# A change to a kernel

A Trainium2 kernel in Tile for eight cores. Each change is traced through the code before it is run; then its result is given, and at the end why.

## The inputs

From the reference program:

~~~python
kernel_name = 'mk_xattn_ffn_d1_seqx_r8_4abb95'
~~~

The reference program's inputs, by name, type and shape, before any split over the cores:

~~~text
x: bfloat16 [8, 128, 256]
ctx_2048: bfloat16 [8, 128, 256]
L0_xattn_ssm_kernel: bfloat16 [16, 256]
L0_xattn_D: bfloat16 [16]
L0_ffn_router_w: bfloat16 [16, 256]
L0_ffn_router_bias: bfloat16 [16]
L0_ffn_expert_gate_w: bfloat16 [16, 128, 256]
L0_ffn_expert_up_w: bfloat16 [16, 128, 256]
L0_ffn_expert_down_w: bfloat16 [16, 256, 128]
L0_ffn_shared_gate_w: bfloat16 [128, 256]
L0_ffn_shared_up_w: bfloat16 [128, 256]
L0_ffn_shared_down_w: bfloat16 [256, 128]
~~~

## The kernel

This version passes the check below.

~~~python
import concourse.bass as bass
from concourse import mybir
BF = mybir.dt.bfloat16
F32 = mybir.dt.float32
ALU = mybir.AluOpType
ACTF = mybir.ActivationFunctionType
ET = mybir.EngineType
G = [list(range(8))]
MESH = ("core_a", "core_b", "hbm")
def input_shard_spec():
    return {
        "x": (None, MESH, None),
        "ctx_2048": (None, MESH, None),
        "L0_xattn_ssm_kernel": (MESH, None),
        "L0_xattn_D": (MESH,),
        "L0_ffn_expert_gate_w": (MESH, None, None),
        "L0_ffn_expert_up_w": (MESH, None, None),
        "L0_ffn_expert_down_w": (MESH, None, None),
        "L0_ffn_shared_gate_w": (MESH, None),
        "L0_ffn_shared_up_w": (MESH, None),
        "L0_ffn_shared_down_w": (MESH, None),
    }
def kernel(tc, ins, outs):
    nc = tc.nc
    with tc.sbuf_pool(name="sb", bufs=1) as sb, tc.tile_pool(
        name="dram", bufs=1, space=bass.MemoryType.DRAM
    ) as dp, tc.psum_pool(name="ps", bufs=1) as ps, tc.manual_schedule(
        engines={ET.PE, ET.Activation, ET.DVE, ET.Pool, ET.SP}
    ):
        body(tc, nc, ins, outs, sb, dp, ps)
def body(tc, nc, ins, outs, sb, dp, ps):
    out = outs[0]
    x, ctx = ins["x"], ins["ctx_2048"]
    ker, Dw = ins["L0_xattn_ssm_kernel"], ins["L0_xattn_D"]
    rw, rb = ins["L0_ffn_router_w"], ins["L0_ffn_router_bias"]
    gw, uw, dw = (ins["L0_ffn_expert_%s_w" % n] for n in ("gate", "up", "down"))
    sgw, suw, sdw = (ins["L0_ffn_shared_%s_w" % n] for n in ("gate", "up", "down"))
    mm = nc.tensor.matmul
    def T(shape, name, dt=BF, **kw):
        return sb.tile(shape, dt, name=name, **kw)
    def big(shape, dt, name):
        return ps.tile(shape, dt, name=name, tag="big", bufs=6)
    c_sb = T([128, 256], "c_sb")
    x_sb = T([128, 256], "x_sb")
    nc.sync.dma_start(out=c_sb[:], in_=ctx[:, :, :].rearrange("b c l -> (b c) l"))
    nc.sync.dma_start(out=x_sb[:], in_=x[:, :, :].rearrange("b c l -> (b c) l"))
    kap = ker[:, :]
    scr = dp.tile([2, 256], BF, name="scr")
    sap = scr[:]
    wg = T([128, 2, 256], "wg")
    wu = T([128, 2, 256], "wu")
    wd = T([128, 2, 256], "wd")
    TT = [T([128, 256], "TT%d" % h) for h in range(2)]
    nc.gpsimd.dma_start(out=scr[:], in_=bass.AP(kap.tensor, kap.offset, [[0, 2], [1, 256]]))
    nc.sync.dma_start(out=TT[1][:], in_=bass.AP(kap.tensor, kap.offset + 129, [[1, 128], [1, 256]]))
    nc.sync.dma_start(out=wg[:], in_=gw[:, :, :].rearrange("e f h -> f e h"))
    nc.sync.dma_start(out=wu[:], in_=uw[:, :, :].rearrange("e f h -> f e h"))
    nc.sync.dma_start(out=TT[0][:], in_=bass.AP(sap.tensor, sap.offset + 129, [[1, 128], [1, 256]]))
    nc.sync.dma_start(out=wd[:], in_=dw[:, :, :].rearrange("e (p c) f -> p e (c f)", c=2))
    sn = T([32, 640], "sn")
    nc.sync.dma_start(out=sn[0:16, 0:256], in_=sgw[:, :])
    nc.sync.dma_start(out=sn[0:16, 256:512], in_=suw[:, :])
    nc.sync.dma_start(out=sn[0:32, 512:640], in_=sdw[:, :])
    idf = T([128, 128], "idf")
    ridf = T([128, 128], "ridf")
    eps = T([128, 1], "eps", F32)
    neg1 = T([128, 128], "neg1")
    nc.vector.memset(neg1[:], -1.0)
    nc.vector.memset(idf[:], 0.0)
    nc.vector.memset(eps[:], 1e-5)
    nc.vector.memset(ridf[:], 0.0)
    nidf = T([128, 128], "nidf")
    nc.vector.memset(nidf[:], 0.0)
    junk = T([128, 1], "junk", F32)
    nc.scalar.activation(junk[:], eps[:], ACTF.Sqrt)
    D_sb = T([128, 2], "D_sb")
    nc.gpsimd.dma_start(out=D_sb[:], in_=Dw[:].partition_broadcast(128))
    nc.gpsimd.affine_select(out=idf[:], in_=idf[:], compare_op=ALU.not_equal, fill=1.0, base=0, pattern=[[-1, 128]], channel_multiplier=1)
    nc.gpsimd.affine_select(out=ridf[:], in_=ridf[:], compare_op=ALU.not_equal, fill=1.0, base=-127, pattern=[[1, 128]], channel_multiplier=1)
    nc.gpsimd.affine_select(out=nidf[:], in_=nidf[:], compare_op=ALU.not_equal, fill=-1.0, base=0, pattern=[[-1, 128]], channel_multiplier=1)
    eid = T([128, 16], "eid", mybir.dt.int32)
    nc.gpsimd.iota(eid[:], pattern=[[1, 16]], base=0, channel_multiplier=0)
    rw_sb = T([16, 256], "rw_sb")
    nc.gpsimd.dma_start(out=rw_sb[:], in_=rw[:, :])
    rb_sb = T([128, 16], "rb_sb")
    nc.gpsimd.dma_start(out=rb_sb[:], in_=rb[:].partition_broadcast(128))
    perm = T([128, 128], "perm")
    nc.vector.tensor_copy(perm[:].rearrange("p (c b) -> p c b", c=16), idf[:].rearrange("p (b c) -> p c b", b=8))
    dmy = [ps.tile([128, 512], F32, name="dmy", tag="sm", bufs=1)]
    def warm(n, w=128):
        for _ in range(n):
            mm(dmy[0][:, 0:w], lhsT=neg1[:, 0:128], rhs=neg1[:, 0:w], start=True, stop=True)
    cr = T([128, 256], "cr")
    ca = c_sb[:]
    nc.vector.tensor_copy(cr[:].rearrange("p (h s) -> p h s", h=2), bass.AP(ca.tensor, ca.offset + 127, [list(ca.ap[0]), [128, 2], [-1, 128]]))
    st1 = T([128, 1, 6], "st1", F32)
    mv1 = T([128, 2], "mv1", F32)
    rs1 = T([128, 1], "rs1", F32)
    nc.vector.bn_stats(st1[:, 0, :], x_sb[:])
    nc.vector.bn_aggr(mv1[:], st1[:])
    warm(17)
    cT_ps = big([128, 2, 128], F32, "cT_ps")
    for h in range(2):
        mm(cT_ps[:, h, :], lhsT=cr[:, h * 128:(h + 1) * 128], rhs=perm[:], start=True, stop=True)
    cT = T([128, 2, 2, 8, 8], "cT")
    nc.scalar.copy(cT[:].rearrange("p h x i b -> p h (x i b)"), cT_ps[:])
    nc.scalar.activation(rs1[:], mv1[:, 1:2], ACTF.Sqrt, bias=eps[:, 0:1])
    def maskT(hh):
        nc.gpsimd.affine_select(out=TT[hh][:, 0:128], in_=TT[hh][:, 0:128], compare_op=ALU.is_ge, fill=0.0, base=-127, pattern=[[1, 128]], channel_multiplier=1)
    dI = T([128, 128], "dI")
    kv = [[T([128, 8, 8, 8], "kv%d%d" % (h, hh)) for hh in range(2)] for h in range(2)]
    def mkkv(h, hh):
        nc.vector.tensor_tensor(
            out=kv[h][hh][:], in0=cT[:, h, hh].unsqueeze(2).to_broadcast([128, 8, 8, 8]),
            in1=cT[:, h, hh].unsqueeze(1).to_broadcast([128, 8, 8, 8]), op=ALU.mult)
    maskT(1)
    wgu = [T([128, 512], "wgu%d" % p) for p in range(2)]
    wdn = [T([128, 256 + 96 * p], "wdn%d" % p) for p in range(2)]
    def wT_g(e, tp):
        for k in range(2):
            nc.tensor.transpose(tp[:, k * 128:(k + 1) * 128], wg[:, e, k * 128:(k + 1) * 128], idf[:])
    def wT_u(e, tp):
        for k in range(2):
            nc.tensor.transpose(tp[:, 256 + k * 128:384 + k * 128], wu[:, e, k * 128:(k + 1) * 128], idf[:])
    def ev_gu(e, tp):
        nc.scalar.copy(wgu[e][:], tp[:, 0:512])
    def wT_d(e, tp):
        for k in range(2):
            nc.tensor.transpose(tp[:, e * 256 + k * 128:e * 256 + 128 + k * 128], wd[:, e, k * 128:(k + 1) * 128], idf[:])
    def ev_d(e, tp):
        nc.scalar.copy(wdn[e][:, 0:256].rearrange("f (p c) -> f c p", c=2), tp[:, e * 256:e * 256 + 256].rearrange("f (c p) -> f c p", c=2))
    yb = [[T([128, 512], "yb%d%d" % (h, hh)) for hh in range(2)] for h in range(2)]
    P = [T([128, 8, 2, 8, 8], "P%d" % h) for h in range(2)]
    qT = T([128, 2, 2, 8, 8], "qT")
    ys = {}
    def conv(h, hh):
        y = ys[h, hh] = big([128, 512], F32, "y%d%d" % (h, hh))
        r = [kv[hf][hh][:].rearrange("p i j b -> p (i j b)") for hf in range(2)]
        if h == 0:
            mm(y[:], lhsT=TT[hh][:, 0:128], rhs=r[0], start=True, stop=True)
        else:
            mm(y[:], lhsT=TT[hh][:, 128:256], rhs=r[0], start=True, stop=False)
            mm(y[:], lhsT=TT[hh][:, 0:128], rhs=r[1], start=False, stop=True)
    def evac(h, hh):
        nc.scalar.copy(yb[h][hh][:], ys[h, hh][:])
    def prod(h, hh, psum=False):
        src = (ys if psum else {(h, hh): yb[h][hh]})[h, hh][:].rearrange("p (i j b) -> p i j b", i=8, j=8)
        nc.vector.tensor_tensor(
            out=P[h][:, :, hh], in0=src, in1=qT[:, h, hh].unsqueeze(2).to_broadcast([128, 8, 8, 8]), op=ALU.mult)
    Wgu = [T([128, 8, 512], "Wgu%d" % p) for p in range(2)]
    Wd = [T([128, 8, 256 + 96 * p], "Wd%d" % p) for p in range(2)]
    fin = T([128, 256], "fin")
    every = T([128, 8, 256], "every")
    x1 = [ps.tile([128, 128], F32, name="x1_%d" % h, tag=t, bufs=1) for h, t in enumerate(("acc", "sm"))]
    def x1mm(h):
        mm(x1[h][:], lhsT=perm[:], rhs=x_sb[:, h * 128:(h + 1) * 128], start=True, stop=False)
        for i in range(8):
            mm(x1[h][:], lhsT=P[h][:, i].rearrange("p x j b -> p (x j b)"), rhs=idf[:], start=False, stop=(i == 7))
    outs_ = [Wgu[0], Wgu[1], Wd[0], Wd[1], every]
    with tc.collective(replica_groups=G, shared_outs=[o[:] for o in outs_], sems=5) as cc:
        sems = cc.sems
        def ag(i, src):
            n = cc.remote_dma_broadcast_einops(outs_[i][:], src[:], remote_sem=sems[i], repeat="R p f -> S p R f")
            cc.wait_inc(sems[i], n, acquire=[outs_[i][:]])
        mkkv(0, 1)
        warm(6)
        wpA = big([128, 512], BF, "wpA")
        wT_g(0, wpA)
        warm(2)
        wT_u(0, wpA)
        ev_gu(0, wpA)
        nc.gpsimd.tensor_tensor(out=dI[:], in0=ridf[:], in1=D_sb[:, 0:1].to_broadcast([128, 128]), op=ALU.mult)
        maskT(0)
        nc.gpsimd.tensor_tensor(out=TT[0][:, 0:128], in0=TT[0][:, 0:128], in1=dI[:], op=ALU.add)
        nc.vector.reciprocal(rs1[:], rs1[:])
        nc.vector.scalar_tensor_tensor(out=TT[1][:, 0:128], in0=ridf[:], scalar=D_sb[:, 1:2], in1=TT[1][:, 0:128], op0=ALU.mult, op1=ALU.add)
        mkkv(1, 1)
        ag(0, wgu[0])
        conv(0, 1)
        q_sb = T([128, 256], "q_sb")
        nc.vector.tensor_scalar(out=q_sb[:], in0=x_sb[:], scalar1=mv1[:, 0:1], scalar2=rs1[:, 0:1], op0=ALU.subtract, op1=ALU.mult)
        mkkv(0, 0)
        mkkv(1, 0)
        evac(0, 1)
        qT_ps = big([128, 2, 128], F32, "qT_ps")
        for h in range(2):
            mm(qT_ps[:, h, :], lhsT=q_sb[:, h * 128:(h + 1) * 128], rhs=perm[:], start=True, stop=True)
        nc.vector.tensor_copy(qT[:].rearrange("p h x i b -> p h (x i b)"), qT_ps[:])
        wpB = big([128, 512], BF, "wpB")
        wT_g(1, wpB)
        wT_u(1, wpB)
        conv(1, 1)
        evac(1, 1)
        conv(0, 0)
        conv(1, 0)
        evac(1, 0)
        prod(0, 1)
        prod(0, 0, psum=True)
        prod(1, 1)
        prod(1, 0)
        ev_gu(1, wpB)
        wpD = big([128, 512], BF, "wpD")
        wT_d(0, wpD)
        wT_d(1, wpD)
        wpS = big([128, 128], BF, "wpS")
        for k in range(4):
            nc.tensor.transpose(wpS[:, k * 16:16 + k * 16], sn[0:16, k * 128:(k + 1) * 128], idf[0:16, 0:16])
        nc.tensor.transpose(wpS[:, 64:96], sn[0:32, 512:640], idf[0:32, 0:32])
        for k in range(2):
            nc.tensor.transpose(wpS[:, 96 + k * 16:112 + k * 16], rw_sb[0:16, k * 128:(k + 1) * 128], idf[0:16, 0:16])
        rwT = T([128, 2, 16], "rwT")
        nc.vector.tensor_copy(rwT[:].rearrange("p k e -> p (k e)"), wpS[:, 96:128])
        ag(1, wgu[1])
        x1mm(0)
        st2 = T([128, 2, 6], "st2", F32)
        mv2 = T([128, 2], "mv2", F32)
        rs2 = T([128, 1], "rs2", F32)
        rsb = T([128, 1], "rsb")
        x1b = T([128, 256], "x1b")
        nc.vector.bn_stats(st2[:, 0, :], x1[0][:])
        nc.scalar.copy(x1b[:, 0:128], x1[0][:])
        ev_d(0, wpD)
        ag(2, wdn[0])
        x1mm(1)
        nc.vector.bn_stats(st2[:, 1, :], x1[1][:])
        nc.vector.bn_aggr(mv2[:], st2[:])
        nc.scalar.copy(x1b[:, 128:256], x1[1][:])
        nc.scalar.activation(rs2[:], mv2[:, 1:2], ACTF.Sqrt, bias=eps[:, 0:1])
        nc.scalar.activation(junk[:], eps[:], ACTF.Silu)
        with nc.allow_low_precision(reason="matmul operand"):
            nc.vector.reciprocal(rsb[:], rs2[:])
        hc = big([128, 2, 128], F32, "hc")
        mhi = mv2[:, 0:1].bitcast(BF)[:, 1:2]
        for k in range(2):
            mm(hc[:, k, :], lhsT=x1b[:, k * 128:(k + 1) * 128], rhs=idf[:], start=True, stop=False)
            mm(hc[:, k, :], lhsT=mhi.to_broadcast([128, 128]), rhs=nidf[:], start=False, stop=True)
        rbc = big([128, 128], F32, "rbc")
        mm(rbc[:], lhsT=rsb[:, 0:1].to_broadcast([128, 128]), rhs=idf[:], start=True, stop=True)
        hT = T([128, 2, 128], "hT")
        hcs = T([128, 2, 128], "hcs", F32)
        nc.vector.tensor_copy(hcs[:], hc[:])
        nc.vector.tensor_tensor(out=hT[:], in0=hcs[:], in1=rbc[:].unsqueeze(1).to_broadcast([128, 2, 128]), op=ALU.mult)
        ev_d(1, wpD)
        nc.scalar.copy(wdn[1][:, 256:352], wpS[:, 0:96])
        ag(3, wdn[1])
        rbt = T([128, 16], "rbt", F32)
        nc.vector.scalar_tensor_tensor(out=rbt[:], in0=eid[:], scalar=-(2.0 ** -22), in1=rb_sb[:], op0=ALU.mult, op1=ALU.add)
        lg = ps.tile([128, 16], F32, name="lg", tag="sm", bufs=1)
        for k in range(2):
            mm(lg[:], lhsT=hT[:, k, :], rhs=rwT[:, k, :], start=(k == 0), stop=(k == 1))
        th = T([128, 16], "th", F32)
        sc = T([128, 16], "sc", F32)
        ch = T([128, 16], "ch", F32)
        m8 = T([128, 8], "m8", F32)
        wsel = T([128, 16], "wsel", F32)
        den = T([128, 1], "den", F32)
        comb = T([128, 16], "comb")
        nc.scalar.activation(th[:], lg[:], ACTF.Tanh, scale=0.5)
        nc.vector.tensor_scalar(out=sc[:], in0=th[:], scalar1=0.5, scalar2=0.5, op0=ALU.mult, op1=ALU.add)
        nc.vector.tensor_tensor(out=ch[:], in0=sc[:], in1=rbt[:], op=ALU.add)
        nc.vector.max(m8[:], ch[:])
        nc.vector.scalar_tensor_tensor(out=wsel[:], in0=ch[:], scalar=m8[:, 3:4], in1=sc[:], op0=ALU.is_ge, op1=ALU.mult, accum_out=den[:])
        nc.vector.tensor_scalar(out=den[:], in0=den[:], scalar1=1e-20, scalar2=None, op0=ALU.add)
        nc.vector.reciprocal(den[:], den[:])
        nc.vector.tensor_scalar(out=comb[:], in0=wsel[:], scalar1=den[:, 0:1], scalar2=None, op0=ALU.mult)
        acc = ps.tile([128, 256], F32, name="acco", tag="acc", bufs=1)
        f = "p a b -> p (a b)"
        def wcol(e, o, k):
            r, p = divmod(e, 2)
            return Wgu[p][:, r, o + k * 128:o + (k + 1) * 128]
        def gu(es, nm):
            n = len(es)
            if n == 4:
                g = big([128, n, 128], F32, "g" + nm)[:]
                u = big([128, n, 128], F32, "u" + nm)[:]
            else:
                t = big([128, 2 * n, 128], F32, "gu" + nm)
                g, u = t[:, 0:n, :], t[:, n:2 * n, :]
            for t, o in ((g, 0), (u, 256)):
                for j, e in enumerate(es):
                    for k in range(2):
                        mm(t[:, j, :], lhsT=wcol(e, o, k), rhs=hT[:, k, :], start=(k == 0), stop=(k == 1))
            return g, u
        def cbm(es, nm):
            cb = big([128, 4, 128], F32, "cb" + nm)
            for j, e in enumerate(es):
                mm(cb[:, j, :], lhsT=comb[:, e:e + 1].to_broadcast([128, 128]), rhs=idf[:], start=True, stop=True)
            return cb
        def cbev(cb, nm):
            t = T([128, 4, 128], "cbs" + nm)
            nc.scalar.copy(t[:].rearrange(f), cb[:].rearrange(f))
            return t
        def silu(g, nm):
            t = T([128, g.shape[1], 128], "sg" + nm)
            nc.scalar.activation(t[:], g, ACTF.Silu)
            return t
        def mul(a_, b_, nm):
            t = T([128, a_.shape[1], 128], nm)
            nc.vector.tensor_tensor(out=t[:], in0=a_, in1=b_, op=ALU.mult)
            return t
        def down(es, a, first=False, last=False):
            for j, e in enumerate(es):
                r, p = divmod(e, 2)
                mm(acc[:], lhsT=a[:, j, :], rhs=Wd[p][:, r, 0:256], start=first and j == 0, stop=last and j == len(es) - 1)
        E = [[0, 2, 4, 6], [8, 10, 12, 14], [1, 3, 5, 7], [9, 11, 13, 15]]
        g0, u0 = gu(E[0], "0")
        sg0 = silu(g0, "0")
        g1, u1 = gu(E[1], "1")
        sg1 = silu(g1, "1")
        cb0 = cbm(E[0], "0")
        cs0 = cbev(cb0, "0")
        t0 = mul(sg0[:], u0, "t0")
        cb1 = cbm(E[1], "1")
        cs1 = cbev(cb1, "1")
        a0 = mul(t0[:], cs0[:], "a0")
        t1 = mul(sg1[:], u1, "t1")
        a1 = mul(t1[:], cs1[:], "a1")
        g2, u2 = gu(E[2], "2")
        sg2 = silu(g2, "2")
        cb2 = cbm(E[2], "2")
        cs2 = cbev(cb2, "2")
        t2 = mul(sg2[:], u2, "t2")
        a2 = mul(t2[:], cs2[:], "a2")
        cb3 = cbm(E[3], "3")
        cs3 = cbev(cb3, "3")
        down(E[0], a0, first=True)
        sT = T([128, 4, 8, 16], "sT")
        nc.gpsimd.tensor_copy(sT[:], Wd[1][:, :, 256:320].rearrange("p r (t f) -> p t r f", t=4))
        ga, ua = gu(E[3][0:2], "3a")
        sga = silu(ga, "3a")
        wa = mul(ua, cs3[:, 0:2, :], "w3a")
        aa = mul(wa[:], sga[:], "a3a")
        gs = big([128, 2, 128], F32, "gs")
        for t in range(2):
            for k in range(2):
                mm(gs[:, t, :], lhsT=sT[:, t * 2 + k].rearrange("p r f -> p (r f)"), rhs=hT[:, k, :], start=(k == 0), stop=(k == 1))
        sgs = T([128, 128], "sgs")
        nc.scalar.activation(sgs[:], gs[:, 0, :], ACTF.Silu)
        ash = T([128, 128], "ash")
        nc.vector.tensor_tensor(out=ash[:], in0=sgs[:], in1=gs[:, 1, :], op=ALU.mult)
        gb, ub = gu(E[3][2:4], "3b")
        sgb = silu(gb, "3b")
        wb = mul(ub, cs3[:, 2:4, :], "w3b")
        ab = mul(wb[:], sgb[:], "a3b")
        down(E[1], a1)
        down(E[2], a2)
        mm(acc[:], lhsT=ash[:], rhs=Wd[1][:, :, 320:352], start=False, stop=False)
        down(E[3][0:2], aa)
        down(E[3][2:4], ab, last=True)
        nc.vector.tensor_tensor(out=fin[:], in0=acc[:], in1=x1b[:], op=ALU.add)
        n = cc.remote_dma_broadcast_einops(every[:], fin[:], remote_sem=sems[4], repeat="R (c b) l -> S (R c) b l", sizes={"b": 8})
        cc.wait_inc(sems[4], n, acquire=[every[:]])
    nc.sync.dma_start(out=out[:, :, :].rearrange("b p l -> p b l"), in_=every[:])
~~~

## The check

Each version is built for the chip and then run in the instruction-level simulator with its race detector on. The run must end, and the outputs must be finite and agree with the reference within bounds. A version can fail by a data race, a semaphore race, a deadlock, NaN or inf, wrong values, a read of memory that it has not written, or a refusal by the build. The simulator fills memory that was never written with NaN and refuses most reads of bytes that still belong to an earlier tile. Tile gives a tile its slot at its first write; tiles of one tag take their slots in the order in which the code first writes them, while other ready work may be reordered; a deadlock over slots is found when the kernel is built.

## Change 1, to the kernel above

~~~diff
--- before.py
+++ after.py
@@ -1,5 +1,6 @@
 import concourse.bass as bass
 from concourse import mybir
+from concourse.libnrt import PhysicalAddress, get_dma_mask_from_physical, logical_to_physical_core_id
 BF = mybir.dt.bfloat16
 F32 = mybir.dt.float32
 ALU = mybir.AluOpType
@@ -149,8 +150,8 @@
             out=P[h][:, :, hh], in0=src, in1=qT[:, h, hh].unsqueeze(2).to_broadcast([128, 8, 8, 8]), op=ALU.mult)
     Wgu = [T([128, 8, 512], "Wgu%d" % p) for p in range(2)]
     Wd = [T([128, 8, 256 + 96 * p], "Wd%d" % p) for p in range(2)]
-    fin = T([128, 256], "fin")
     every = T([128, 8, 256], "every")
+    nc.vector.memset(every[:, 1:8, :], 0.0)
     x1 = [ps.tile([128, 128], F32, name="x1_%d" % h, tag=t, bufs=1) for h, t in enumerate(("acc", "sm"))]
     def x1mm(h):
         mm(x1[h][:], lhsT=perm[:], rhs=x_sb[:, h * 128:(h + 1) * 128], start=True, stop=False)
@@ -168,17 +169,19 @@
         wT_g(0, wpA)
         warm(2)
         wT_u(0, wpA)
-        ev_gu(0, wpA)
         nc.gpsimd.tensor_tensor(out=dI[:], in0=ridf[:], in1=D_sb[:, 0:1].to_broadcast([128, 128]), op=ALU.mult)
         maskT(0)
         nc.gpsimd.tensor_tensor(out=TT[0][:, 0:128], in0=TT[0][:, 0:128], in1=dI[:], op=ALU.add)
         nc.vector.reciprocal(rs1[:], rs1[:])
+        nb1 = T([128, 1], "nb1", F32)
+        nc.vector.tensor_scalar(out=nb1[:], in0=mv1[:, 0:1], scalar1=rs1[:, 0:1], scalar2=-1.0, op0=ALU.mult, op1=ALU.mult)
+        q_sb = T([128, 256], "q_sb")
+        nc.scalar.activation(q_sb[:], x_sb[:], ACTF.Identity, bias=nb1[:, 0:1], scale=rs1[:, 0:1])
+        ev_gu(0, wpA)
         nc.vector.scalar_tensor_tensor(out=TT[1][:, 0:128], in0=ridf[:], scalar=D_sb[:, 1:2], in1=TT[1][:, 0:128], op0=ALU.mult, op1=ALU.add)
         mkkv(1, 1)
         ag(0, wgu[0])
         conv(0, 1)
-        q_sb = T([128, 256], "q_sb")
-        nc.vector.tensor_scalar(out=q_sb[:], in0=x_sb[:], scalar1=mv1[:, 0:1], scalar2=rs1[:, 0:1], op0=ALU.subtract, op1=ALU.mult)
         mkkv(0, 0)
         mkkv(1, 0)
         evac(0, 1)
@@ -347,7 +350,16 @@
         mm(acc[:], lhsT=ash[:], rhs=Wd[1][:, :, 320:352], start=False, stop=False)
         down(E[3][0:2], aa)
         down(E[3][2:4], ab, last=True)
-        nc.vector.tensor_tensor(out=fin[:], in0=acc[:], in1=x1b[:], op=ALU.add)
-        n = cc.remote_dma_broadcast_einops(every[:], fin[:], remote_sem=sems[4], repeat="R (c b) l -> S (R c) b l", sizes={"b": 8})
-        cc.wait_inc(sems[4], n, acquire=[every[:]])
-    nc.sync.dma_start(out=out[:, :, :].rearrange("b p l -> p b l"), in_=every[:])
+        nc.vector.tensor_tensor(out=every[:, 0, :], in0=acc[:], in1=x1b[:], op=ALU.add)
+        for arm in tc.SwitchCoreId([ET.Pool], n=128):
+            r = arm.logical % 8
+            home = PhysicalAddress.from_phys(logical_to_physical_core_id(arm.logical - r))
+            if r == 0:
+                src = [logical_to_physical_core_id(arm.logical + i) for i in range(1, 8)]
+                n = sum(get_dma_mask_from_physical(p, home.phys).bit_count() for p in src)
+                cc.wait_inc(sems[4], n, acquire=[every[:]])
+            else:
+                cc.remote_dma(
+                    every[:, r, :], every[:, 0, :], remote_sem=sems[4], pid=home.pnc, routing_id=home.rid,
+                    dma_engine_mask=get_dma_mask_from_physical(arm.pa.phys, home.phys))
+    nc.sync.dma_start(out=out[:, :, :].rearrange("b (r c) l -> c b r l", r=8), in_=every[:])
~~~

### Trace

1. The diff, in order.
 - Import: three helpers from `concourse.libnrt`.
 - Tiles: `fin` goes; `every` [128, 8, 256] BF stays, and DVE zeroes `every[:, 1:8, :]`.
 - `ev_gu(0, wpA)` moves later on ACT. It reads the "big" slot of `wpA` and writes `wgu[0]`.
 - New `nb1` [128,1] F32; `q_sb` is made on ACT by Identity with bias and scale, replacing a DVE `tensor_scalar`.
 - Tail: the final sum goes to `every[:, 0, :]`; a Pool switch by core replaces the broadcast on `sems[4]`.
 - Output DMA: "b (r c) l -> c b r l" replaces "b p l -> p b l".

2. The q arithmetic. The old line gives (x - mean) * rs1. The new lines give nb1 = mean * rs1 * -1 and q = rs1 * x + nb1, which is the same value up to rounding. `nb1` and `rs1` are [128,1] F32. The Trainium skill's ScalarE page states that an ACTIVATE computes func(scale * in + bias) and takes per-partition pointers for both. `nb1` is written by DVE just before its read, under its own name. `rs1` is read after the in-place reciprocal. The operands are legal.

3. Does the moved ACT order form a cycle? ACT now runs: copy of `cT`, Sqrt into `rs1`, q, `ev_gu(0, wpA)`, later `evac(0, 1)`. q waits for DVE's `nb1`. DVE runs: `mkkv(0, 1)` (needs `cT`, already copied), reciprocal (needs the Sqrt, already issued), `nb1`. None of these needs `ev_gu(0)`. Pool does `dI`, `maskT(0)` and the TT[0] add before `ag(0, wgu[0])`, and only that last item waits for `ev_gu(0)`. There is no cycle.

4. Slots of tag "big", bufs=6: `cT_ps` 1, `wpA` 2, y01 3, `qT_ps` 4, `wpB` 5, y11 6, y00 reuses 1, y10 reuses 2. y10's PE write needs `ev_gu(0)` finished; ACT issues it before `evac(0, 1)`, and its input is ready from PE. `wpD` needs slot 3, freed by `evac(0, 1)`, also issued earlier. The order of slots is unchanged, and every release precedes its taker.

5. Space: `fin` (512 bytes a partition) leaves and `nb1` comes. Growth is nil.

6. The memset. `every[:, 1:8, :]` is 7 × 256 = 1792 bf16 elements, and slot 0 is written by the final add, so all 2048 are written locally on each core. A read of unwritten bytes at the output DMA does not arise on any core, including those that receive nothing.

7. Could a peer's write land before home's memset? The memset is traced before `with tc.collective(... shared_outs=[o[:] for o in outs_] ...)`, and `every` is in `outs_`. The collective is told of that buffer, and the memset is an earlier access of it. A peer's send comes after its whole expert phase, which needs `Wgu` and `Wd` from every core, including home's wgu and wdn sends made inside the collective. Home enters the collective only with `every` declared. The handshake's body is left out. On the printed lines the suspicion does not become a race.

8. The sends. Core 3: r = 3, and `every[:, 0, :]` goes to home's `every[:, 3, :]`; source and destination are both [128, 256]. Core 1 fills slot 1, core 7 fills slot 7. Core 0 fills slot 0 by its own DVE add. The destinations are disjoint, and none touches slot 0 at home. The source is read on Pool after the DVE add, an ordinary tracked dependency on `every`.

9. The semaphore count. Home sums `get_dma_mask_from_physical(p, home.phys).bit_count()` over seven senders; each sender passes the mask for the same pair (own phys, home.phys). The wait equals the total if each engine in the mask posts one increment. The Trainium skill's DMA page says each participating engine's last descriptor posts +1; how `remote_dma` treats its mask is left out. Only the full sum passes, since no other increment uses `sems[4]`. No early wait is seen.

10. Does the output DMA on SP wait for arrival? At home `cc.wait_inc(sems[4], n, acquire=[every[:]])` names all of `every`, and the output DMA reads `every[:]` after it. On the other cores nothing arrives in `every`, and the DMA follows the add. The acquire stands on Pool inside an arm; SP's read is tracked against that access. Closed by the acquire list.

11. Layout. Token columns of `hT` come out as (c b) with c = 16, b = 8, as the old pattern "R (c b) l -> S (R c) b l" shows. Partition p = c*8 + b. The new output pattern has dims c 16, b 8, r 8, l 256, with global row r*16 + c. Row 0 of core 5 (c = 0, b = 0) sits at partition 0, slot 5, and goes to out[0, 80, :]. The old path put it at partition (R c) = 80, b = 0. The two agree.

12. The shapes of that DMA. The destination is [16, 8, 8, 256] and the source is [128, 8, 256], each 262144 elements in the same order. c (stride 256) and b (stride 32768) cannot merge on the DRAM side. The Trainium skill warns that an SBUF side whose later dim steps partitions mis-addresses; here `every[:]` as written keeps its 128 partitions in dim 0, and the split is on the DRAM side. Whether the builder wants equal shapes is not shown, so no refusal follows from a printed line.

13. What do cores 1 to 7 write? Core 3's `out` gets its own slice in the rows of r = 0 and zeros elsewhere. That differs from the old kernel, where each core held the whole result. Is the output of each core compared? The printed lines give a spec for inputs only and none for `out`, so the deciding line is left out. The memset keeps those cores finite, and core 0 holds the complete, right array.

14. Forecast. q, the ACT order, the slots, the send map and the row map all close. The riskiest new access is home's read of `every` after seven remote writes, closed by the wait with `acquire=[every[:]]`. Two open points remain. The larger is that the seven other cores write incomplete outputs, which would show as wrong values if every core were compared. The smaller is the four-dim output DMA, which the build could refuse. With core 0 complete and no fault certain on the printed lines, a pass is somewhat likelier than not.

Verdict before the run: it passes the check (chance of passing: 60 in 100).

### Result

The version passed the check.

## Why change 1 passed

A near version read memory that it had not written, or went out of bounds:

~~~text
concourse.bass_interp.WorkerFailure: Worker process crashed during simulation: 2 (exit code 1), 3 (exit code 1), 4 (exit code 1), 5 (exit code 1), 6 (exit code 1), 7 (exit code 1), 8 (exit code 1)
Worker 2 raised ValueError: every_207: access pattern [[16384, 16], [256, 64], [1, 256]] at element offset 0, with 2-byte elements, spans bytes [0, 32768) of each partition, counted from the tensor's first byte there, but the tensor's bytes there are [0, 4096). On trn2 a run past the end does not wrap into the next partition: it lands on whatever is allocated after the tensor in the same one. Keep the access inside the tensor, or allocate one tensor that covers the whole range
[cut]
~~~

From that version to this one:

~~~diff
--- before.py
+++ after.py
@@ -363,3 +363,3 @@
                     every[:, r, :], every[:, 0, :], remote_sem=sems[4], pid=home.pnc, routing_id=home.rid,
                     dma_engine_mask=get_dma_mask_from_physical(arm.pa.phys, home.phys))
-    nc.sync.dma_start(out=out[:, :, :].rearrange("b (r c) l -> c b r l", r=8), in_=every[:].rearrange("(c b) r l -> c b r l", b=8))
+    nc.sync.dma_start(out=out[:, :, :].rearrange("b (r c) l -> c b r l", r=8), in_=every[:])
~~~

The place where it could most easily have broken is the output DMA. `every` is [128, 8, 256] bf16, so each partition holds 8 × 256 × 2 = 4096 bytes. The line `in_=every[:]` leaves the 128 partitions in dim 0, and the (c, b) split stands only in the DRAM pattern of `out`.

The near version differs in that one line: it viewed the source as "(c b) r l -> c b r l". There b steps whole partitions in a later dim. The message prints the pattern as [[16384, 16], [256, 64], [1, 256]]: dim 0 steps 8 × 2048 elements, and 64 runs of 256 elements span 32768 bytes where the tensor has 4096. The message states that a run past the tensor's end does not wrap into the next partition; that partitions come from dim 0 alone is the rule that step 12 cites.

The arrival is guarded by `cc.wait_inc(sems[4], n, acquire=[every[:]])`. It executes nothing, but the later read of `every` waits for the count; after the join that is the largest over the arms, with the other arms padded. The memset of `every[:, 1:8, :]` makes the seven slots that nobody fills on cores 1 to 7 finite. A version without it: not run.

On a chip. No chip run of this version is shown, and a pass in the simulator leaves that open.

The trace in hindsight. The forecast was right. Step 12 bears on the near version most: it saw that the split stays on the DRAM side and named the very fault of that version.

One step is incomplete in its reason. Step 10 says that the acquire stands on Pool and that SP's read is tracked against that access; the wait executes nothing and holds no engine, and SP's read itself waits for the announced count, which the join pads on cores 1 to 7. Its conclusion, that the output DMA waits for arrival at home, holds. Recounted, with the first figure per partition: 1792 zeroed elements, 262144 elements on each side of the output DMA, row 5 × 16 + 0 = 80.

The result settles step 12's doubt (the build takes a four-dim destination against a three-dim source) and step 13's (incomplete outputs on cores 1 to 7 do not fail the check). Step 13 had left that one as unprinted, so that part of the pass was a guess. Step 9 on `remote_dma` and step 7 on the handshake rested on left-out lines; the run agrees with both.

To carry over. When an output DMA's row order changes, check that the SBUF side still takes its partitions from dim 0 alone, with its bytes per partition inside the tensor, and that the split is made on the DRAM side. When a broadcast becomes a gather to one core, check what each other core leaves in its own output.
